# A change to a kernel

A Trainium2 kernel in Tile for eight cores. Each change is traced through the code before it is run; then its result is given, and at the end why.

## The inputs

From the reference program:

~~~python
kernel_name = 'mk_cond_resid_d4_seqx_r2_9fddeb'
~~~

The reference program's inputs, by name, type and shape, before any split over the cores:

~~~text
x: bfloat16 [4, 1024, 512]
cond_1024: bfloat16 [4, 512]
L1_cond_Wx: bfloat16 [512, 2048]
L1_cond_Wh: bfloat16 [512, 2048]
L1_cond_b: bfloat16 [2048]
L2_cond_W_f: bfloat16 [512, 512]
L2_cond_b_f: bfloat16 [512]
L2_cond_W_i: bfloat16 [512, 512]
L2_cond_b_i: bfloat16 [512]
L2_cond_W_h: bfloat16 [512, 512]
L2_cond_b_h: bfloat16 [512]
L3_cond_Wx: bfloat16 [512, 2048]
L3_cond_Wh: bfloat16 [512, 2048]
L3_cond_b: bfloat16 [2048]
~~~

## The kernel

This version passes the check below.

~~~python
from concourse import mybir
import concourse.bass as bass
from concourse.masks import make_identity
from concourse.replica_groups import get_cc_xor_peer_info
ACT = mybir.ActivationFunctionType
OP = mybir.AluOpType
AX = mybir.AxisListType
BF = mybir.dt.bfloat16
F32 = mybir.dt.float32
SWEEPS = 3
T = 128
BLOCKS = ((0, 128), (128, 128), (256, 128), (384, 128))
PAIRS = ((0, 128), (128, 128))
LAST_PAIRS = ((0, 64), (64, 64), (128, 64), (192, 64))
NL = len(LAST_PAIRS)
NX = 2 * (SWEEPS + 1)
POOL, SP = mybir.EngineType.Pool, mybir.EngineType.SP
CHIP_ARMS = 128
GATES = (0, 3, 1, 2)
def input_shard_spec():
    return {}
def prefix_tree(eng, v, keep=lambda i: i):
    s = 1
    while s < 1024:
        a, c = v[:, 2 * s - 1::2 * s], v[:, s - 1::2 * s]
        keep(eng.tensor_tensor(out=a, in0=a, in1=c, op=OP.add))
        s *= 2
    s = 256
    while s >= 1:
        a, c = v[:, 3 * s - 1::2 * s], v[:, 2 * s - 1:1024 - s:2 * s]
        keep(eng.tensor_tensor(out=a, in0=a, in1=c, op=OP.add))
        s //= 2
def sequential(tc, ins, out):
    nc = tc.nc
    x, cond = ins["x"], ins["cond_1024"]
    with tc.sbuf_pool(name="seq", bufs=1) as sb, tc.psum_pool(name="seq_ps", bufs=2) as ps:
        ident = sb.tile([128, 128], BF, name="s_ident")
        make_identity(nc, ident[:])
        iota = sb.tile([128, 1024], F32, name="s_iota")
        nc.gpsimd.iota(iota[:], pattern=[[1, 1024]], base=0, channel_multiplier=0, allow_small_or_imprecise_dtypes=True)
        ones = sb.tile([128, 1024], F32, name="s_ones")
        nc.vector.memset(ones[:], 1.0)
        rows = sb.tile([128, 128], BF, name="s_rows")
        nc.vector.memset(rows[:], 0.0)
        nc.sync.dma_start(out=rows[0:16, :], in_=cond.rearrange("b (k p) -> (b k) p", p=128))
        nc.sync.dma_start(out=rows[16:32, :], in_=ins["L1_cond_b"].rearrange("(k p) -> k p", p=128))
        nc.sync.dma_start(out=rows[32:48, :], in_=ins["L3_cond_b"].rearrange("(k p) -> k p", p=128))
        for g, nm in enumerate(("L2_cond_b_f", "L2_cond_b_i", "L2_cond_b_h")):
            nc.sync.dma_start(out=rows[48 + 4 * g:52 + 4 * g, :], in_=ins[nm].rearrange("(k p) -> k p", p=128))
        vec = sb.tile([128, 64], F32, name="s_vec")
        pv = ps.tile([128, 1024], BF, name="s_pt")
        nc.tensor.transpose(pv[:, 0:128], rows[:], ident[:])
        nc.vector.tensor_copy(vec[:], pv[:, 0:64])
        h0 = vec[:, 0:16].rearrange("p (b k) -> p k b", k=4)
        X = sb.tile([128, 4, 4, 1024], BF, name="s_X")
        def batch(k, b):
            return X[:, k, bass.ds(b, 1), :].rearrange("p o t -> p (o t)")
        with tc.For_i(0, 4) as b:
            xs = sb.tile([128, 8, 512], BF, name="s_xs")
            nc.sync.dma_start(out=xs[:], in_=x[bass.ds(b, 1)].rearrange("o (c p) d -> p (o c) d", p=128))
            rv = sb.tile([128, 4], F32, name="s_rv")
            nc.vector.tensor_copy(rv[:], vec[:, bass.ds(b * 4, 4)])
            for k in range(4):
                pt = ps.tile([128, 1024], BF, name="s_pt")
                for t in range(8):
                    nc.tensor.transpose(pt[:, t * 128:(t + 1) * 128], xs[:, t, k * 128:(k + 1) * 128], ident[:])
                ax = sb.tile([128, 1024], F32, name="s_f0")
                pi = sb.tile([128, 1024], F32, name="s_f1")
                cum = sb.tile([128, 1024], F32, name="s_f2")
                st = sb.tile([128, 4], F32, name="s_st")
                nc.scalar.activation(ax[:], pt[:], ACT.Abs, accum_out=st[:, 0:1])
                nc.vector.reciprocal(st[:, 0:1], st[:, 0:1])
                nc.vector.tensor_scalar(out=st[:, 0:1], in0=st[:, 0:1], scalar1=2.0, scalar2=None, op0=OP.mult)
                nc.scalar.activation(pi[:], ax[:], ACT.Exp, scale=st[:, 0:1], accum_out=st[:, 1:2])
                nc.vector.reciprocal(st[:, 1:2], st[:, 1:2])
                prefix_tree(nc.vector, pi[:])
                nc.vector.tensor_scalar(out=cum[:], in0=pi[:], scalar1=st[:, 1:2], scalar2=0.001, op0=OP.mult, op1=OP.add)
                nc.vector.tensor_scalar(out=pi[:], in0=cum[:], scalar1=rv[:, k:k + 1], scalar2=0.0, op0=OP.is_le, op1=OP.add, accum_out=st[:, 2:3])
                nc.vector.scalar_tensor_tensor(out=pi[:], in0=iota[:], scalar=st[:, 2:3], in1=ax[:], op0=OP.is_equal, op1=OP.mult, accum_out=st[:, 3:4])
                nc.vector.tensor_scalar(out=ax[:], in0=ax[:], scalar1=st[:, 3:4], scalar2=1.0, op0=OP.is_ge, op1=OP.add)
                nc.vector.tensor_tensor(out=batch(k, b), in0=pt[:], in1=ax[:], op=OP.mult)
        def lstm(layer, bias):
            Wx = sb.tile([128, 4, 2048], BF, name="s_Wx")
            Wh = sb.tile([128, 4, 2048], BF, name="s_Wh")
            nc.sync.dma_start(out=Wx[:], in_=ins[layer + "_cond_Wx"][:, :].rearrange("(k p) n -> p k n", p=128))
            nc.sync.dma_start(out=Wh[:], in_=ins[layer + "_cond_Wh"][:, :].rearrange("(k p) n -> p k n", p=128))
            h = sb.tile([128, 4, 4], BF, name="s_h")
            c = sb.tile([128, 4, 4], F32, name="s_c")
            nc.vector.tensor_copy(h[:], h0)
            nc.vector.memset(c[:], 0.0)
            with tc.For_i(0, 1024) as t:
                xt = sb.tile([128, 4, 4], BF, name="s_xt")
                nc.vector.tensor_copy(xt[:].unsqueeze(3), X[:, :, :, bass.ds(t, 1)])
                p = ps.tile([128, 16, 4], F32, name="s_pg")
                for M in range(16):
                    for k in range(4):
                        nc.tensor.matmul(p[:, M], Wx[:, k, M * 128:(M + 1) * 128], xt[:, k], start=(k == 0), stop=False)
                    for k in range(4):
                        nc.tensor.matmul(p[:, M], Wh[:, k, M * 128:(M + 1) * 128], h[:, k], start=False, stop=(k == 3))
                a = sb.tile([128, 16, 4], F32, name="s_a")
                nc.vector.tensor_tensor(out=a[:], in0=p[:], in1=bias.unsqueeze(2).to_broadcast([128, 16, 4]), op=OP.add)
                nc.scalar.activation(a[:, 0:12], a[:, 0:12], ACT.Sigmoid)
                nc.scalar.activation(a[:, 12:16], a[:, 12:16], ACT.Tanh)
                u = sb.tile([128, 4, 4], F32, name="s_u")
                nc.vector.tensor_tensor(out=u[:], in0=a[:, 0:4], in1=a[:, 12:16], op=OP.mult)
                nc.vector.tensor_tensor(out=c[:], in0=a[:, 4:8], in1=c[:], op=OP.mult)
                nc.vector.tensor_tensor(out=c[:], in0=c[:], in1=u[:], op=OP.add)
                nc.scalar.activation(u[:], c[:], ACT.Tanh)
                nc.vector.tensor_tensor(out=h[:], in0=a[:, 8:12], in1=u[:], op=OP.mult)
                nc.vector.tensor_tensor(out=X[:, :, :, bass.ds(t, 1)], in0=xt[:].unsqueeze(3), in1=h[:].unsqueeze(3), op=OP.add)
        lstm("L1", vec[:, 16:32])
        w2 = sb.tile([128, 4, 3, 512], BF, name="s_w2")
        for g, nm in enumerate(("L2_cond_W_f", "L2_cond_W_i", "L2_cond_W_h")):
            w2r = sb.tile([128, 4, 512], BF, name="s_w2r")
            nc.sync.dma_start(out=w2r[:], in_=ins[nm][:, :].rearrange("(m p) d -> p m d", p=128))
            for k in range(4):
                pt = ps.tile([128, 1024], BF, name="s_pt")
                for m in range(4):
                    nc.tensor.transpose(pt[:, m * 128:(m + 1) * 128], w2r[:, m, k * 128:(k + 1) * 128], ident[:])
                nc.vector.tensor_copy(w2[:, k, g], pt[:, 0:512])
        eps = sb.tile([128, 1], F32, name="s_eps")
        nc.vector.memset(eps[:], 1e-8)
        hid = sb.tile([128, 4, 1024], F32, name="s_hid")
        with tc.For_i(0, 4) as b:
            xb = sb.tile([128, 4, 1024], BF, name="s_xb")
            hb = sb.tile([128, 4], F32, name="s_rv")
            nc.vector.tensor_copy(hb[:], vec[:, bass.ds(b * 4, 4)])
            for k in range(4):
                nc.vector.tensor_copy(xb[:, k], batch(k, b))
            for m in range(4):
                f = sb.tile([128, 1024], F32, name="s_f0")
                i_ = sb.tile([128, 1024], F32, name="s_f1")
                n = sb.tile([128, 1024], F32, name="s_f2")
                s = sb.tile([128, 1024], F32, name="s_f3")
                for c in range(2):
                    sl = slice(c * 512, (c + 1) * 512)
                    for g in range(3):
                        p = ps.tile([128, 512], F32, name="s_p2")
                        for k in range(4):
                            nc.tensor.matmul(p[:], w2[:, k, g, m * 128:(m + 1) * 128], xb[:, k, sl], start=(k == 0), stop=(k == 3))
                        nc.scalar.activation((f, i_, n)[g][:, sl], p[:], ACT.Identity if g == 2 else ACT.Sigmoid, bias=vec[:, 48 + 4 * g + m:49 + 4 * g + m])
                nc.vector.scalar_tensor_tensor(out=s[:], in0=f[:], scalar=eps[:], in1=i_[:], op0=OP.add, op1=OP.add)
                nc.vector.reciprocal(s[:], s[:])
                nc.vector.tensor_tensor(out=f[:], in0=f[:], in1=s[:], op=OP.mult)
                nc.vector.tensor_tensor(out=i_[:], in0=i_[:], in1=s[:], op=OP.mult)
                nc.vector.tensor_tensor(out=n[:], in0=n[:], in1=i_[:], op=OP.mult)
                nc.vector.tensor_scalar(out=f[:], in0=f[:], scalar1=eps[:], scalar2=None, op0=OP.add)
                nc.vector.tensor_tensor_scan(out=s[:, ::-1], data0=f[:, ::-1], data1=ones[:], initial=1.0, op0=OP.mult, op1=OP.mult)
                nc.vector.tensor_tensor(out=n[:], in0=n[:], in1=s[:], op=OP.mult)
                nc.vector.tensor_tensor_scan(out=s[:], data0=ones[:], data1=n[:], initial=0.0, op0=OP.mult, op1=OP.add)
                nc.vector.tensor_tensor_scan(out=i_[:], data0=f[:], data1=ones[:], initial=1.0, op0=OP.mult, op1=OP.mult)
                nc.vector.scalar_tensor_tensor(out=hid[:, m], in0=i_[:], scalar=hb[:, m:m + 1], in1=s[:], op0=OP.mult, op1=OP.add)
            for m in range(4):
                nc.vector.tensor_tensor(out=batch(m, b), in0=xb[:, m], in1=hid[:, m], op=OP.add)
        lstm("L3", vec[:, 32:48])
        with tc.For_i(0, 4) as b:
            xs = sb.tile([128, 8, 512], BF, name="s_xs")
            xb = sb.tile([128, 4, 1024], BF, name="s_xb")
            for k in range(4):
                nc.vector.tensor_copy(xb[:, k], batch(k, b))
            for t in range(8):
                pt = ps.tile([128, 1024], BF, name="s_pt")
                for k in range(4):
                    nc.tensor.transpose(pt[:, k * 128:(k + 1) * 128], xb[:, k, t * 128:(t + 1) * 128], ident[:])
                nc.scalar.activation(xs[:, t], pt[:, 0:512], ACT.Copy)
            nc.sync.dma_start(out=out[bass.ds(b, 1)].rearrange("o (c p) d -> p (o c) d", p=128), in_=xs[:])
def kernel(tc, ins, outs):
    nc = tc.nc
    x, cond = ins["x"], ins["cond_1024"]
    out = outs[0]
    pid = nc.partition_id()
    half = nc.snap(pid % 2)
    b = nc.snap(pid // 2)
    partner = nc.snap(b * 2 + (1 - half))
    groups = [list(range(8))]
    with tc.sbuf_pool(name="sb", bufs=1) as sb, tc.psum_pool(name="ps", bufs=8) as ps:
        def psum(shape, dt=F32):
            t = ps.tile([128, 1024 // (1 if dt == BF else 2)], dt, name="pst", tag="g")
            n = 1
            for s in shape[1:]:
                n *= s
            ap = t[:, 0:n]
            if len(shape) == 3:
                ap = ap.rearrange("p (a b) -> p a b", a=shape[1])
            return ap
        xd = sb.tile([128, 8, 256], BF, name="xd", tag="xd")
        xt = sb.tile([128, 4, 512], BF, name="xt", tag="xt")
        rows = sb.tile([128, 128], BF, name="rows")
        nc.sync.dma_start(
            out=xd[:],
            in_=x[bass.ds(b, 1), :, bass.ds(half * 256, 256)].rearrange("o (c p) d -> p (o c) d", p=128),
        )
        nc.sync.dma_start(
            out=xt[:],
            in_=x[bass.ds(b, 1), bass.ds(half * 512, 512), :].rearrange("o (c p) d -> p (o c) d", p=128),
        )
        nc.vector.memset(rows[:], 0.0)
        nc.sync.dma_start(out=rows[0:4, :], in_=cond[bass.ds(b, 1), :].rearrange("o (k p) -> (o k) p", p=128))
        nc.sync.dma_start(out=rows[4:6, :], in_=cond[bass.ds(b, 1), bass.ds(half * 256, 256)].rearrange("o (k p) -> (o k) p", p=128))
        nc.sync.dma_start(out=rows[6:22, :], in_=ins["L1_cond_b"].rearrange("(k p) -> k p", p=128))
        rows2 = sb.tile([128, 128], BF, name="rows2")
        nc.vector.memset(rows2[:], 0.0)
        W = {}
        for nm in ("L1_cond_Wx", "L1_cond_Wh"):
            W[nm] = sb.tile([128, 4, 2048], BF, name=nm, tag=nm[3:])
            nc.sync.dma_start(out=W[nm][:], in_=ins[nm][:, :].rearrange("(k p) n -> p k n", p=128))
            if nm == "L1_cond_Wx":
                nc.sync.dma_start(out=rows2[0:16, :], in_=ins["L3_cond_b"].rearrange("(k p) -> k p", p=128))
                for g, nm2 in enumerate(("L2_cond_b_f", "L2_cond_b_i", "L2_cond_b_h")):
                    nc.sync.dma_start(out=rows2[16 + 4 * g:20 + 4 * g, :], in_=ins[nm2].rearrange("(k p) -> k p", p=128))
                w2raw = sb.tile([128, 3, 4, 512], BF, name="w2raw", tag="w2raw")
                for g, nm2 in enumerate(("L2_cond_W_f", "L2_cond_W_i", "L2_cond_W_h")):
                    nc.sync.dma_start(out=w2raw[:, g], in_=ins[nm2][:, :].rearrange("(m p) d -> p m d", p=128))
        ident = sb.tile([128, 128], BF, name="ident")
        make_identity(nc, ident[:])
        iota = sb.tile([128, 1024], F32, name="iota", tag="u_all")
        nc.gpsimd.iota(iota[:], pattern=[[1, 1024]], base=0, channel_multiplier=0, allow_small_or_imprecise_dtypes=True)
        row = sb.tile([128, 1], F32, name="row")
        nc.gpsimd.iota(row[:], pattern=[[0, 1]], base=0, channel_multiplier=1, allow_small_or_imprecise_dtypes=True)
        tri = sb.tile([128, 512], BF, name="tri")
        nc.vector.tensor_scalar(out=tri[:], in0=iota[:, 0:512], scalar1=row[:], scalar2=None, op0=OP.is_ge)
        ones = sb.tile([128, 1024], F32, name="ones")
        nc.vector.memset(ones[:], 1.0)
        eps = sb.tile([128, 1], F32, name="eps")
        nc.vector.memset(eps[:], 1e-8)
        first8 = sb.tile([128, 8], F32, name="first8")
        nc.vector.memset(first8[:], 0.0)
        nc.vector.memset(first8[:, 0:1], 1.0)
        is0 = sb.tile([128, 1], F32, name="is0")
        nc.vector.tensor_copy(is0[:], first8[:, bass.ds(pid, 1)])
        chk = [sb.tile([128, 3 * NL + 2], F32, name=f"chk{i}") for i in range(2)]
        for t in chk:
            nc.vector.memset(t[:], 0.0)
        okay = [sb.tile([128, 1], F32, name=f"okay{i}") for i in range(2)]
        ok_all = sb.tile([128, 8, 1], F32, name="ok_all")
        bad = sb.tile([128, 1], mybir.dt.int32, name="bad")
        c01 = sb.tile([128, 2], F32, name="c01")
        nc.vector.memset(c01[:, 0:1], 0.0)
        nc.vector.memset(c01[:, 1:2], 1.0)
        odd = sb.tile([128, 1], F32, name="odd")
        nc.vector.tensor_copy(odd[:], c01[:, bass.ds(half, 1)])
        even = sb.tile([128, 1], F32, name="even")
        nc.vector.tensor_scalar(out=even[:], in0=odd[:], scalar1=-1.0, scalar2=1.0, op0=OP.mult, op1=OP.add)
        thr_in = sb.tile([128, 2], F32, name="thr_in")
        thr_all = sb.tile([128, 8, 2], F32, name="thr_all")
        l2_in = sb.tile([128, 8], F32, name="l2_in")
        l2_all = sb.tile([128, 8, 8], F32, name="l2_all")
        bnd_in = sb.tile([128, NX, 8], F32, name="bnd_in")
        bnd_all = [sb.tile([128, 8, 8], F32, name=f"bnd_all{i}") for i in range(NX)]
        osb = [sb.tile([128, 512], BF, name=f"osb{i}") for i in range(NL)]
        obuf = [sb.tile([128, 7, 512], BF, name=f"oall{i}") for i in range(4)]
        oall = [t[:] for t in obuf]
        shared = [thr_all[:], l2_all[:], ok_all[:]] + [t[:] for t in obuf] + [t[:] for t in bnd_all]
        with tc.collective(replica_groups=groups, shared_outs=shared, sems=NX + 3 + NL) as cc:
            sems = list(cc.sems)
            def bcast(dst, src, sem):
                return cc.remote_dma_broadcast_einops(dst, src, remote_sem=sem, repeat="R p f -> S p R f")
            def warm(n, src):
                p = psum([128, 512])
                for _ in range(n):
                    nc.tensor.matmul(p, ident[:], src, start=True, stop=True)
            ax = sb.tile([128, 2, 1024], F32, name="ax", tag="big0")
            pi = sb.tile([128, 2, 1024], F32, name="pi", tag="big1")
            cum = sb.tile([128, 4112], F32, name="cum", tag="c")[:, 0:2048].rearrange("p (a b) -> p a b", a=2)
            s1 = sb.tile([128, 2], F32, name="s1")
            sc = sb.tile([128, 2], F32, name="sc")
            Ssum = sb.tile([128, 2], F32, name="Ssum")
            idx = sb.tile([128, 2], F32, name="idx")
            keep = tc.keep_in_program_order
            def choose(j):
                v = pi[:, j]
                keep(nc.vector.tensor_scalar(out=cum[:, j], in0=v, scalar1=Ssum[:, j:j + 1], scalar2=0.001, op0=OP.mult, op1=OP.add))
                keep(nc.vector.tensor_scalar(out=v, in0=cum[:, j], scalar1=rv[:, j:j + 1], scalar2=0.0, op0=OP.is_le, op1=OP.add, accum_out=idx[:, j:j + 1]))
                keep(nc.vector.scalar_tensor_tensor(out=v, in0=iota[:], scalar=idx[:, j:j + 1], in1=ax[:, j], op0=OP.is_equal, op1=OP.mult, accum_out=thr_in[:, j:j + 1]))
            for j in (1, 0):
                pt = psum([128, 1024], BF)
                for t in range(8):
                    nc.tensor.transpose(pt[:, t * 128:(t + 1) * 128], xd[:, t, j * 128:(j + 1) * 128], ident[:])
                nc.scalar.activation(ax[:, j], pt, ACT.Abs, accum_out=s1[:, j:j + 1])
                nc.vector.reciprocal(sc[:, j:j + 1], s1[:, j:j + 1])
                nc.vector.tensor_scalar(out=sc[:, j:j + 1], in0=sc[:, j:j + 1], scalar1=2.0, scalar2=None, op0=OP.mult)
            pv = psum([128, 128], BF)
            nc.tensor.transpose(pv, rows[:], ident[:])
            vec = sb.tile([128, 32], F32, name="vec")
            nc.vector.tensor_copy(vec[:], pv[:, 0:32])
            h0 = vec[:, 0:4]
            rv = vec[:, 4:6]
            bias1 = vec[:, 6:22]
            base8 = sb.tile([128, 8], F32, name="base8")
            nc.vector.memset(base8[:], 0.0)
            nc.vector.tensor_scalar(out=base8[:, 0:4], in0=h0, scalar1=even[:], scalar2=None, op0=OP.mult)
            nc.scalar.activation(pi[:, 1], ax[:, 1], ACT.Exp, scale=sc[:, 1:2], accum_out=Ssum[:, 1:2])
            prefix_tree(nc.gpsimd, pi[:, 1], keep)
            nc.scalar.activation(pi[:, 0], ax[:, 0], ACT.Exp, scale=sc[:, 0:1], accum_out=Ssum[:, 0:1])
            keep(nc.vector.reciprocal(Ssum[:], Ssum[:]))
            prefix_tree(nc.vector, pi[:, 0], keep)
            choose(0)
            choose(1)
            inc = bcast(thr_all[:], thr_in[:], sems[NX])
            xTa = sb.tile([128, 8, 512], BF, name="xTa", tag="xTa")
            xT, xa = xTa[:, 0:4], xTa[:, 4:8]
            for k in range(4):
                pt = psum([128, 512], BF)
                for t in range(4):
                    nc.tensor.transpose(pt[:, t * 128:(t + 1) * 128], xt[:, t, k * 128:(k + 1) * 128], ident[:])
                nc.scalar.activation(xa[:, k], pt, ACT.Abs)
                nc.scalar.activation(xT[:, k], pt, ACT.Copy)
            pv = psum([128, 128], BF)
            nc.tensor.transpose(pv, rows2[:], ident[:])
            vec2 = sb.tile([128, 32], F32, name="vec2")
            nc.scalar.activation(vec2[:], pv[:, 0:32], ACT.Copy)
            bias3 = vec2[:, 0:16]
            bf_, bi_, bh_ = vec2[:, 16:20], vec2[:, 20:24], vec2[:, 24:28]
            w2 = sb.tile([128, 4, 3, 512], BF, name="w2")
            for g in range(3):
                for k in range(4):
                    pt = psum([128, 512], BF)
                    for m in range(4):
                        nc.tensor.transpose(pt[:, m * 128:(m + 1) * 128], w2raw[:, g, m, k * 128:(k + 1) * 128], ident[:])
                    nc.scalar.activation(w2[:, k, g], pt, ACT.Copy)
            for j in range(2):
                spare = sb.tile([128, 512], BF, name="spare", tag="dh", bufs=2)
                nc.scalar.activation(spare[:], pi[:, j, 0:512], ACT.Copy)
                warm(9 if j == 0 else 4, spare[:])
            cc.wait_inc(sems[NX], inc, acquire=[thr_all[:]])
            thr = sb.tile([128, 4], F32, name="thr")
            nc.vector.tensor_copy(thr[:].rearrange("p (a b) -> p a b", a=2), thr_all[:, bass.ds(b * 2, 2), :])
            X = sb.tile([128, 4, 512], BF, name="X")
            for lo, n in reversed(BLOCKS):
                sl = slice(lo, lo + n)
                for k in range(4):
                    nc.vector.tensor_scalar(out=xa[:, k, sl], in0=xa[:, k, sl], scalar1=thr[:, k:k + 1], scalar2=1.0, op0=OP.is_ge, op1=OP.add)
                nc.vector.tensor_tensor(out=X[:, :, sl], in0=xT[:, :, sl], in1=xa[:, :, sl], op=OP.mult)
            xw = sb.tile([128, 16, 512], BF, name="xw")
            u_all = sb.tile([128, 4, 512], BF, name="u_all", tag="u_all")
            f_all = sb.tile([128, 4, 512], BF, name="f_all", tag="xd")
            o_all = sb.tile([128, 4, 512], BF, name="o_all", tag="xt")
            h_even = [sb.tile([128, 4, 256], BF, name=f"h_even{i}") for i in range(2)]
            h_odd = sb.tile([128, 4, 2, 130], BF, name="h_odd")
            cbuf = sb.tile([128, 2, 4, 514], F32, name="cbuf", tag="c")
            nc.vector.memset(bnd_in[:], 0.0)
            def lstm(Wx, Wh, bias, x0, stats, finish=None, meanwhile=None):
                changed, squares, done = [], [], []
                nc.vector.memset(h_odd[:, :, :, 0:1], 0.0)
                halves = [(S, r) for S in range(1, SWEEPS + 1) for r in (1, 0)]
                units = [(0, None, B, lo, n) for B, (lo, n) in reversed(list(enumerate(BLOCKS)))]
                for S, r in halves:
                    for B, (lo, n) in reversed(list(enumerate(LAST_PAIRS if (S, r) == halves[-1] else PAIRS))):
                        units.append((S, r, B, lo, n))
                def is_last(S, r):
                    return (S, r) == halves[-1]
                def own(S, r, lo, n):
                    return slice(lo, lo + n) if S == 0 else slice(2 * lo + r, 2 * (lo + n) + r - 1, 2)
                def span(S, lo, n):
                    return (lo, n) if S == 0 else (2 * lo, 2 * n)
                def c_bufs(S, r):
                    i = 0 if S == 0 else 1 + halves.index((S, r))
                    return cbuf[:, (i + 1) % 2], cbuf[:, i % 2]
                def change(S, B, lo, n):
                    old = h_even[S % 2][:, :, lo:lo + n]
                    new = o_all[:, :, 2 * lo:2 * (lo + n):2] if S == SWEEPS else h_even[(S + 1) % 2][:, :, lo:lo + n]
                    dh = sb.tile([128, 4, T], BF, name="dh", bufs=2)[:, :, 0:n]
                    tail = S == SWEEPS and finish is not None and B < 2
                    keep((nc.vector if tail else nc.gpsimd).tensor_tensor(out=dh, in0=new, in1=old, op=OP.subtract))
                    col = NL * (S - SWEEPS + 1) + B
                    def square():
                        sq = sb.tile([128, 4, T], BF, name="sq", bufs=2)[:, :, 0:n]
                        if tail:
                            keep(nc.vector.scalar_tensor_tensor(out=sq, in0=dh, scalar=1.0, in1=dh, op0=OP.mult, op1=OP.mult, accum_out=stats[:, col:col + 1]))
                        else:
                            keep(nc.scalar.activation(sq, dh, ACT.Square, accum_out=stats[:, col:col + 1]))
                        if S < SWEEPS:
                            keep(nc.scalar.activation(sq, new, ACT.Square, accum_out=stats[:, 2 * NL + B:2 * NL + B + 1]))
                    squares.append(square)
                def run_checks():
                    while squares:
                        squares.pop(0)()
                    while changed:
                        change(*changed.pop(0))
                def ends_changed():
                    cp, cn = c_bufs(*halves[-1])
                    ends = slice(129, 514, 128)
                    dc = sb.tile([128, 4, 4], F32, name="dc", bufs=2)
                    keep(nc.vector.tensor_tensor(out=dc[:], in0=cn[:, :, ends], in1=cp[:, :, ends], op=OP.subtract))
                    keep(nc.vector.scalar_tensor_tensor(out=dc[:], in0=dc[:], scalar=1.0, in1=dc[:], op0=OP.mult, op1=OP.mult, accum_out=stats[:, 3 * NL:3 * NL + 1]))
                    keep(nc.vector.scalar_tensor_tensor(out=dc[:], in0=cn[:, :, ends], scalar=1.0, in1=cn[:, :, ends], op0=OP.mult, op1=OP.mult, accum_out=stats[:, 3 * NL + 1:3 * NL + 2]))
                def gate(S, r, B, lo, n, g):
                    on_pe = S > 0 and (g >= 2 or is_last(S, r))
                    ts = own(S, r, lo, n)
                    p = psum([128, 4, n])
                    if S > 0:
                        bk = lo // 128
                        moving = (lambda k: h_even[S % 2][:, k, lo:lo + n]) if r == 1 else (lambda k: h_odd[:, k, bk, lo - 128 * bk:lo - 128 * bk + n])
                    for m in range(4):
                        M = g * 4 + m
                        if on_pe:
                            nc.tensor.matmul(p[:, m], ident[:], xw[:, M, ts], start=True, stop=False)
                        for k in range(4):
                            if S == 0:
                                nc.tensor.matmul(p[:, m], Wx[:, k, M * 128:(M + 1) * 128], X[:, k, lo:lo + n], start=(k == 0), stop=(k == 3))
                            else:
                                nc.tensor.matmul(p[:, m], Wh[:, k, M * 128:(M + 1) * 128], moving(k), start=(k == 0 and not on_pe), stop=(k == 3))
                    xws = xw[:, g * 4:g * 4 + 4, ts]
                    fn = ACT.Tanh if g == 3 else ACT.Sigmoid
                    if g == 1:
                        gtile = f_all[:, :, ts]
                    elif g == 2 and S == SWEEPS:
                        gtile = o_all[:, :, ts]
                    else:
                        gtile = sb.tile([128, 4, T], BF, name=f"gate{g}", bufs=2)[:, :, 0:n]
                    if S == 0:
                        keep(nc.vector.tensor_tensor(out=xws, in0=p, in1=bias[:, g * 4:g * 4 + 4].unsqueeze(2).to_broadcast([128, 4, n]), op=OP.add))
                        if g == 2:
                            gtile, xws = gtile[:, :, 0:n // 2], xws[:, :, 0::2]
                        keep(nc.scalar.activation(gtile, xws, fn))
                    else:
                        if not on_pe:
                            keep(nc.vector.tensor_tensor(out=p, in0=p, in1=xws, op=OP.add))
                        keep(nc.scalar.activation(gtile, p, fn))
                    return gtile
                def scans(ms, S, r, B, lo, n, o):
                    cp, cn = c_bufs(S, r)
                    t, nt = span(S, lo, n)
                    for m in ms:
                        init = cp[:, m, t + 1:t + 2] if S > 0 else 0.0
                        keep(nc.vector.tensor_tensor_scan(out=cn[:, m, t + 2:t + 2 + nt], data0=f_all[:, m, t:t + nt], data1=u_all[:, m, t:t + nt], initial=init, op0=OP.mult, op1=OP.add))
                def squash(S, r, B, lo, n, o):
                    cn = c_bufs(S, r)[1]
                    t, nt = span(S, lo, n)
                    if S == 0:
                        src = cn[:, :, t + 2:t + 2 + nt:2]
                    elif is_last(S, r):
                        src = cn[:, :, t + 2:t + 2 + nt]
                    else:
                        src = cn[:, :, t + 2 + r:t + 2 + nt:2]
                    tch = sb.tile([128, 4, T], BF, name="tch", bufs=2)[:, :, 0:src.shape[2]]
                    keep(nc.scalar.activation(tch, src, ACT.Tanh))
                    return tch
                def exchange(xi, cn, h):
                    if h is not None:
                        keep(nc.gpsimd.tensor_copy(bnd_in[:, xi, 0:4].unsqueeze(2), h))
                    keep(nc.gpsimd.tensor_copy(bnd_in[:, xi, 4:8].unsqueeze(2), cn[:, :, 513:514]))
                    bcast(bnd_all[xi][:], bnd_in[:, xi], sems[xi])
                def receive(xi):
                    cc.wait_inc(sems[xi], 16, acquire=[bnd_all[xi][:]])
                    st = sb.tile([128, 8], F32, name="st", bufs=2)
                    keep(nc.vector.scalar_tensor_tensor(
                        out=st[:].unsqueeze(1), in0=bnd_all[xi][:, bass.ds(partner, 1), :], scalar=odd[:], in1=base8[:].unsqueeze(1), op0=OP.mult, op1=OP.add))
                    keep(nc.vector.tensor_copy(h_odd[:, :, 0, 0:1], st[:, 0:4].unsqueeze(2)))
                    keep(nc.vector.tensor_copy(cbuf[:, :, :, 1:2], st[:, 4:8].unsqueeze(1).unsqueeze(3).to_broadcast([128, 2, 4, 1])))
                def output(tch, S, r, B, lo, n, o):
                    cn = c_bufs(S, r)[1]
                    t, nt = span(S, lo, n)
                    if S == 0:
                        keep(nc.vector.tensor_tensor(out=h_even[1][:, :, lo // 2:(lo + n) // 2], in0=o, in1=tch, op=OP.mult))
                        if B == 3:
                            exchange(x0, cn, None)
                    elif r == 1:
                        bk = lo // 128
                        keep(nc.vector.tensor_tensor(out=h_odd[:, :, bk, 1:129], in0=o, in1=tch, op=OP.mult))
                        if bk == 1:
                            exchange(x0 + S, cn, h_odd[:, :, 1, 128:129])
                    elif not is_last(S, r):
                        keep(nc.vector.tensor_tensor(out=h_even[(S + 1) % 2][:, :, lo:lo + n], in0=o, in1=tch, op=OP.mult))
                    else:
                        ts = slice(t, t + nt)
                        keep(nc.vector.tensor_tensor(out=o_all[:, :, ts], in0=o_all[:, :, ts], in1=tch, op=OP.mult))
                        keep(nc.vector.tensor_tensor(out=X[:, :, ts], in0=X[:, :, ts], in1=o_all[:, :, ts], op=OP.add))
                    if r == 0 and S >= SWEEPS - 1:
                        changed.append((S, B, lo, n))
                prev = None
                for S, r, B, lo, n in units:
                    if prev is not None:
                        scans((0, 1), *prev)
                    i_ = gate(S, r, B, lo, n, 0)
                    if prev is not None:
                        scans((2, 3), *prev)
                    g_ = gate(S, r, B, lo, n, 3)
                    if prev is not None:
                        tch = squash(*prev)
                    eng = nc.vector if is_last(S, r) and B == 0 else nc.gpsimd
                    keep(eng.tensor_tensor(out=u_all[:, :, own(S, r, lo, n)], in0=i_, in1=g_, op=OP.mult))
                    f_ = gate(S, r, B, lo, n, 1)
                    if prev is not None:
                        output(tch, *prev)
                    while done:
                        finish(done.pop())
                    o_ = gate(S, r, B, lo, n, 2)
                    if S > 0 and lo == 128 and r == 0:
                        receive(x0 + S)
                    elif (S, r, lo) == (1, 1, 0):
                        receive(x0)
                    elif r == 0 and lo == 0 and S < SWEEPS:
                        keep(nc.gpsimd.tensor_copy(h_odd[:, :, 1, 0:1], h_odd[:, :, 0, 128:129]))
                    run_checks()
                    prev = (S, r, B, lo, n, o_)
                    if is_last(S, r) and finish is not None and B < NL - 1:
                        done.append(B + 1)
                scans(range(4), *prev)
                if meanwhile is not None:
                    meanwhile()
                output(squash(*prev), *prev)
                if finish is not None:
                    while done:
                        finish(done.pop())
                    finish(0)
                def last_checks():
                    run_checks()
                    run_checks()
                    ends_changed()
                return last_checks
            def converged(stats, okay):
                nl = 3 * NL
                p = psum([128, 20])
                nc.tensor.matmul(p[:, 0:nl + 2], ones[:, 0:128], stats[:, 0:nl + 2], start=True, stop=True)
                d = sb.tile([128, 16], F32, name="d", bufs=2)
                keep(nc.vector.tensor_reduce(out=d[:, 0:3], in_=p[:, 0:nl].rearrange("p (a b) -> p a b", a=3), axis=AX.X, op=OP.add))
                keep(nc.vector.tensor_copy(d[:, 3:5], p[:, nl:nl + 2]))
                D3, D4, H3, DC, C = (d[:, i:i + 1] for i in range(5))
                keep(nc.vector.scalar_tensor_tensor(out=d[:, 8:9], in0=H3, scalar=2.0 ** -12, in1=D4, op0=OP.mult, op1=OP.is_ge))
                keep(nc.vector.scalar_tensor_tensor(out=d[:, 9:10], in0=H3, scalar=2.0 ** -16, in1=D4, op0=OP.mult, op1=OP.is_ge))
                keep(nc.vector.scalar_tensor_tensor(out=d[:, 12:13], in0=D4, scalar=2.0 ** 18, in1=D4, op0=OP.mult, op1=OP.mult))
                keep(nc.vector.scalar_tensor_tensor(out=d[:, 10:11], in0=D3, scalar=H3, in1=d[:, 12:13], op0=OP.mult, op1=OP.is_ge))
                keep(nc.vector.scalar_tensor_tensor(out=d[:, 11:12], in0=C, scalar=2.0 ** -12, in1=DC, op0=OP.mult, op1=OP.is_ge))
                keep(nc.vector.tensor_tensor(out=d[:, 9:10], in0=d[:, 9:10], in1=d[:, 10:11], op=OP.max))
                keep(nc.vector.tensor_tensor(out=d[:, 8:9], in0=d[:, 8:9], in1=d[:, 11:12], op=OP.mult))
                keep(nc.vector.tensor_tensor(out=okay[:], in0=d[:, 8:9], in1=d[:, 9:10], op=OP.mult))
            def load3(nm):
                W[nm] = sb.tile([128, 4, 2048], BF, name=nm, tag=nm[3:])
                nc.sync.dma_start(out=W[nm][:], in_=ins[nm][:, :].rearrange("(k p) n -> p k n", p=128))
            fgs, igs, infos, parts = {}, {}, {}, {}
            def proj(g, m, sl=slice(0, 512)):
                p = parts.pop((g, m), None)
                if p is None:
                    p = psum([128, 512])
                for k in range(4):
                    nc.tensor.matmul(p[:, sl], w2[:, k, g, m * 128:(m + 1) * 128], X[:, k, sl], start=(k == 0), stop=(k == 3))
                return p
            def l2tile(nm, tag):
                return sb.tile([128, 512], F32, name=nm, tag=tag, bufs=2)
            def fi(g, m, sl):
                tiles, bias = ((fgs, bf_), (igs, bi_))[g]
                if m not in tiles:
                    tiles[m] = l2tile("fg", f"gate{m % 2}") if g == 0 else l2tile("ig", f"gate{2 + m % 2}")
                p = proj(g, m, sl)
                if sl.start > 0:
                    parts[g, m] = p
                keep(nc.scalar.activation(tiles[m][:, sl], p[:, sl], ACT.Sigmoid, bias=bias[:, m:m + 1]))
            FIRST, REST = slice(128, 512), slice(0, 128)
            last_checks = lstm(W["L1_cond_Wx"], W["L1_cond_Wh"], bias1, 0, chk[0], meanwhile=lambda: fi(0, 0, FIRST))
            Q = sb.tile([128, 4, 512], F32, name="Q", tag="big0")
            Pc = sb.tile([128, 4, 512], F32, name="Pc", tag="big1")
            gs = sb.tile([128, 4, 512], F32, name="gs", tag="xTa")
            suf4 = sb.tile([128, 4, 512], F32, name="suf4", tag="w2raw")
            fi(1, 0, FIRST)
            def inverse0(sl):
                keep(nc.vector.scalar_tensor_tensor(out=gs[:, 0, sl], in0=fgs[0][:, sl], scalar=eps[:], in1=igs[0][:, sl], op0=OP.add, op1=OP.add))
                keep(nc.vector.reciprocal(gs[:, 0, sl], gs[:, 0, sl]))
            inverse0(FIRST)
            fi(0, 1, FIRST)
            fi(1, 1, FIRST)
            fi(0, 0, REST)
            fi(1, 0, REST)
            inverse0(REST)
            fi(0, 1, REST)
            fi(1, 1, REST)
            keep(nc.gpsimd.tensor_tensor(out=gs[:, 1], in0=fgs[1][:], in1=igs[1][:], op=OP.add))
            for m in (2, 3):
                fi(0, m, slice(0, 512))
                fi(1, m, slice(0, 512))
                keep(nc.gpsimd.tensor_tensor(out=gs[:, m], in0=fgs[m][:], in1=igs[m][:], op=OP.add))
            load3("L3_cond_Wx")
            load3("L3_cond_Wh")
            def ratio(m):
                keep(nc.vector.tensor_tensor(out=fgs[m][:], in0=fgs[m][:], in1=gs[:, m], op=OP.mult))
                if m == 0:
                    keep(nc.vector.tensor_scalar(out=fgs[m][:], in0=fgs[m][:], scalar1=eps[:], scalar2=None, op0=OP.add))
                else:
                    keep(nc.scalar.activation(fgs[m][:], fgs[m][:], ACT.Identity, bias=eps[:]))
            def info(m):
                infos[m] = l2tile("info", "tch" if m % 2 else "u")
                keep(nc.vector.scalar_tensor_tensor(out=infos[m][:], in0=proj(2, m), scalar=bh_[:, m:m + 1], in1=igs[m][:], op0=OP.add, op1=OP.mult))
            sums = {}
            def products(m, between=None):
                suf = suf4[:, m]
                keep(nc.vector.tensor_tensor_scan(out=suf[:, ::-1], data0=fgs[m][:, ::-1], data1=ones[:, 0:512], initial=1.0, op0=OP.mult, op1=OP.mult))
                keep(nc.vector.tensor_tensor_scan(out=Pc[:, m], data0=fgs[m][:], data1=ones[:, 0:512], initial=1.0, op0=OP.mult, op1=OP.mult))
                if between is not None:
                    between(m)
                keep(nc.gpsimd.tensor_tensor(out=infos[m][:], in0=infos[m][:], in1=gs[:, m], op=OP.mult))
                keep(nc.gpsimd.tensor_tensor(out=infos[m][:], in0=suf, in1=infos[m][:], op=OP.mult))
                keep(nc.gpsimd.tensor_copy(l2_in[:, m:m + 1], suf[:, 0:1]))
                terms = sb.tile([128, 512], BF, name="terms", tag=f"terms{m % 2}")
                keep(nc.scalar.activation(terms[:], infos[m][:], ACT.Copy, accum_out=l2_in[:, 4 + m:5 + m]))
                return terms
            def running_sums(m, terms):
                pt = psum([128, 512], BF)
                for c in range(4):
                    nc.tensor.transpose(pt[:, c * 128:(c + 1) * 128], terms[:, c * 128:(c + 1) * 128], ident[:])
                tt = sb.tile([128, 512], BF, name="tt", tag="sq", bufs=2)
                keep(nc.scalar.activation(tt[:], pt, ACT.Copy))
                sums[m] = psum([128, 512])
                for c in range(4):
                    nc.tensor.matmul(sums[m][:, c * 128:], tt[:, c * 128:(c + 1) * 128], tri[:, 0:512 - c * 128], start=(c == 0), stop=(c == 3))
            keep(nc.scalar.activation(gs[:, 1:4], gs[:, 1:4], ACT.Ln, bias=eps[:]))
            for m in range(1, 4):
                keep(nc.scalar.activation(gs[:, m], gs[:, m], ACT.Exp, scale=-1.0))
            last_checks()
            ratio(0)
            terms = {0: products(0, info)}
            for m in range(1, 4):
                info(m)
            for m in range(1, 4):
                ratio(m)
            for m in range(1, 4):
                terms[m] = products(m)
                running_sums(m - 1, terms[m - 1])
                warm(3, terms[m - 1][:])
            inc = bcast(l2_all[:], l2_in[:], sems[NX + 1])
            running_sums(3, terms[3])
            warm(3, terms[3][:])
            converged(chk[0], okay[0])
            cc.wait_inc(sems[NX + 1], inc, acquire=[l2_all[:]])
            pq = sb.tile([128, 8], F32, name="pq")
            nc.vector.tensor_copy(pq[:].unsqueeze(1), l2_all[:, bass.ds(partner, 1), :])
            al = sb.tile([128, 4], F32, name="al")
            be = sb.tile([128, 4], F32, name="be")
            ga = sb.tile([128, 4], F32, name="ga")
            nc.vector.tensor_scalar(out=al[:], in0=pq[:, 0:4], scalar1=even[:], scalar2=odd[:], op0=OP.mult, op1=OP.add)
            nc.vector.scalar_tensor_tensor(out=be[:], in0=pq[:, 4:8], scalar=odd[:], in1=l2_in[:, 0:4], op0=OP.mult, op1=OP.mult)
            nc.vector.tensor_scalar(out=ga[:], in0=pq[:, 0:4], scalar1=odd[:], scalar2=even[:], op0=OP.mult, op1=OP.add)
            nc.vector.tensor_tensor(out=ga[:], in0=ga[:], in1=h0, op=OP.mult)
            for sl in (slice(384, 512), slice(0, 384)):
                for m in range(4):
                    nc.scalar.activation(Pc[:, m, sl], Pc[:, m, sl], ACT.Identity, scale=ga[:, m:m + 1], bias=be[:, m:m + 1])
                    nc.vector.scalar_tensor_tensor(out=Q[:, m, sl], in0=sums[m][:, sl], scalar=al[:, m:m + 1], in1=X[:, m, sl], op0=OP.mult, op1=OP.add)
                    nc.vector.tensor_tensor(out=X[:, m, sl], in0=Q[:, m, sl], in1=Pc[:, m, sl], op=OP.add)
            def finish(B):
                lo, n = (2 * v for v in LAST_PAIRS[B])
                pt = psum([128, 512], BF)
                for k in range(4):
                    nc.tensor.transpose(pt[0:n, k * 128:(k + 1) * 128], X[:, k, lo:lo + n], ident[:])
                mine, every = osb[B][0:n], oall[B]
                nc.scalar.activation(mine, pt[0:n], ACT.Copy)
                sem = sems[NX + 2 + B]
                rows_out = out.rearrange("b (h r) d -> r (b h) d", h=2)[lo:lo + n]
                for arm in tc.SwitchCoreId([POOL, SP], n=CHIP_ARMS):
                    rank = arm.logical % 8
                    if rank == 0:
                        cc.wait_entry_barrier(synchronizes=[every])
                        nc.sync.dma_start(out=rows_out[:, 0], in_=mine)
                        inc = sum(bin(get_cc_xor_peer_info(arm.logical + q, xor_bit=q).peer_dma_mask).count("1") for q in range(1, 8))
                        cc.wait_inc(sem, inc, acquire=[every])
                        nc.sync.dma_start(out=rows_out[:, 1:8], in_=every)
                    else:
                        to = get_cc_xor_peer_info(arm.logical, xor_bit=rank)
                        cc.remote_dma(
                            every[:, rank - 1], mine, remote_sem=sem,
                            pid=to.peer_pid, routing_id=to.peer_routing_id, dma_engine_mask=to.peer_dma_mask,
                        )
            lstm(W["L3_cond_Wx"], W["L3_cond_Wh"], bias3, SWEEPS + 1, chk[1], finish)()
            converged(chk[1], okay[1])
            nc.vector.tensor_tensor(out=okay[1][:], in0=okay[0][:], in1=okay[1][:], op=OP.mult)
            inc = bcast(ok_all[:], okay[1][:], sems[NX + 2 + NL])
            cc.wait_inc(sems[NX + 2 + NL], inc, acquire=[ok_all[:]])
            nc.vector.tensor_reduce(out=okay[0][:], in_=ok_all[:].rearrange("p a b -> p b a"), axis=AX.X, op=OP.min)
            nc.vector.scalar_tensor_tensor(out=bad[:], in0=okay[0][:], scalar=0.5, in1=is0[:], op0=OP.is_lt, op1=OP.mult)
            redo = nc.values_load(bad[0:1, 0:1], min_val=0, max_val=1)
    with tc.If(redo > 0):
        sequential(tc, ins, out)
~~~

## The check

Each version is built for the chip and then run in the instruction-level simulator with its race detector on. The run must end, and the outputs must be finite and agree with the reference within bounds. A version can fail by a data race, a semaphore race, a deadlock, NaN or inf, wrong values, a read of memory that it has not written, or a refusal by the build. The simulator fills memory that was never written with NaN and refuses most reads of bytes that still belong to an earlier tile. Tile gives a tile its slot at its first write; tiles of one tag take their slots in the order in which the code first writes them, while other ready work may be reordered; a deadlock over slots is found when the kernel is built.

## Change 1, to the kernel above

~~~diff
--- before.py
+++ after.py
@@ -339,7 +339,7 @@
             h_odd = sb.tile([128, 4, 2, 130], BF, name="h_odd")
             cbuf = sb.tile([128, 2, 4, 514], F32, name="cbuf", tag="c")
             nc.vector.memset(bnd_in[:], 0.0)
-            def lstm(Wx, Wh, bias, x0, stats, finish=None, meanwhile=None):
+            def lstm(Wx, Wh, bias, x0, stats, finish=None, meanwhile=None, aside=None):
                 changed, squares, done = [], [], []
                 nc.vector.memset(h_odd[:, :, :, 0:1], 0.0)
                 halves = [(S, r) for S in range(1, SWEEPS + 1) for r in (1, 0)]
@@ -493,6 +493,8 @@
                     elif r == 0 and lo == 0 and S < SWEEPS:
                         keep(nc.gpsimd.tensor_copy(h_odd[:, :, 1, 0:1], h_odd[:, :, 0, 128:129]))
                     run_checks()
+                    if aside is not None and (S, r, B) == (1, 1, 1):
+                        aside()
                     prev = (S, r, B, lo, n, o_)
                     if is_last(S, r) and finish is not None and B < NL - 1:
                         done.append(B + 1)
@@ -578,19 +580,19 @@
                 else:
                     keep(nc.scalar.activation(fgs[m][:], fgs[m][:], ACT.Identity, bias=eps[:]))
             def info(m):
-                infos[m] = l2tile("info", "tch" if m % 2 else "u")
+                infos[m] = sb.tile([128, 512], F32, name="info", tag=f"info{m}")
                 keep(nc.vector.scalar_tensor_tensor(out=infos[m][:], in0=proj(2, m), scalar=bh_[:, m:m + 1], in1=igs[m][:], op0=OP.add, op1=OP.mult))
             sums = {}
-            def products(m, between=None):
+            def inputs(m):
+                keep(nc.gpsimd.tensor_tensor(out=infos[m][:], in0=infos[m][:], in1=gs[:, m], op=OP.mult))
+            def products(m):
                 suf = suf4[:, m]
+                eng = nc.vector if m == 3 else nc.gpsimd
                 keep(nc.vector.tensor_tensor_scan(out=suf[:, ::-1], data0=fgs[m][:, ::-1], data1=ones[:, 0:512], initial=1.0, op0=OP.mult, op1=OP.mult))
+                keep(eng.tensor_tensor(out=infos[m][:], in0=suf, in1=infos[m][:], op=OP.mult))
                 keep(nc.vector.tensor_tensor_scan(out=Pc[:, m], data0=fgs[m][:], data1=ones[:, 0:512], initial=1.0, op0=OP.mult, op1=OP.mult))
-                if between is not None:
-                    between(m)
-                keep(nc.gpsimd.tensor_tensor(out=infos[m][:], in0=infos[m][:], in1=gs[:, m], op=OP.mult))
-                keep(nc.gpsimd.tensor_tensor(out=infos[m][:], in0=suf, in1=infos[m][:], op=OP.mult))
                 keep(nc.gpsimd.tensor_copy(l2_in[:, m:m + 1], suf[:, 0:1]))
-                terms = sb.tile([128, 512], BF, name="terms", tag=f"terms{m % 2}")
+                terms = sb.tile([128, 512], BF, name="terms", tag=f"terms{m}")
                 keep(nc.scalar.activation(terms[:], infos[m][:], ACT.Copy, accum_out=l2_in[:, 4 + m:5 + m]))
                 return terms
             def running_sums(m, terms):
@@ -607,19 +609,22 @@
                 keep(nc.scalar.activation(gs[:, m], gs[:, m], ACT.Exp, scale=-1.0))
             last_checks()
             ratio(0)
-            terms = {0: products(0, info)}
+            info(0)
+            inputs(0)
+            terms = {0: products(0)}
             for m in range(1, 4):
                 info(m)
+                inputs(m)
+            warm(8, terms[0][:])
             for m in range(1, 4):
                 ratio(m)
             for m in range(1, 4):
                 terms[m] = products(m)
                 running_sums(m - 1, terms[m - 1])
-                warm(3, terms[m - 1][:])
+                warm(4, terms[m - 1][:])
             inc = bcast(l2_all[:], l2_in[:], sems[NX + 1])
             running_sums(3, terms[3])
-            warm(3, terms[3][:])
-            converged(chk[0], okay[0])
+            warm(4, terms[3][:])
             cc.wait_inc(sems[NX + 1], inc, acquire=[l2_all[:]])
             pq = sb.tile([128, 8], F32, name="pq")
             nc.vector.tensor_copy(pq[:].unsqueeze(1), l2_all[:, bass.ds(partner, 1), :])
@@ -658,7 +663,7 @@
                             every[:, rank - 1], mine, remote_sem=sem,
                             pid=to.peer_pid, routing_id=to.peer_routing_id, dma_engine_mask=to.peer_dma_mask,
                         )
-            lstm(W["L3_cond_Wx"], W["L3_cond_Wh"], bias3, SWEEPS + 1, chk[1], finish)()
+            lstm(W["L3_cond_Wx"], W["L3_cond_Wh"], bias3, SWEEPS + 1, chk[1], finish, aside=lambda: converged(chk[0], okay[0]))()
             converged(chk[1], okay[1])
             nc.vector.tensor_tensor(out=okay[1][:], in0=okay[0][:], in1=okay[1][:], op=OP.mult)
             inc = bcast(ok_all[:], okay[1][:], sems[NX + 2 + NL])
~~~

### Trace

1. Hunks in order.
 - `lstm` gains `aside=None`.
 - After `run_checks()`, `aside()` runs at unit `(S, r, B) == (1, 1, 1)`.
 - `info` takes a single-slot tag `info{m}` instead of `tch`/`u` with two slots.
 - `inputs(m)` is new: a GpSimd multiply of `infos[m]` by `gs[:, m]`.
 - `products` loses `between`, moves the suffix multiply ahead of the `Pc` scan, uses VectorE for m = 3, and takes tags `terms0..3` instead of `terms0..1`.
 - The calling sequence gets `info(0)`, `inputs`, `warm(8, …)`, and `warm(4, …)` for `warm(3, …)`.
 - `converged(chk[0], okay[0])` moves from before the `l2_all` wait into the second `lstm` as `aside`.

2. `aside`. Units of S = 1, r = 1 run over `reversed(PAIRS)`, so B = 1 (lo 128) comes first, then B = 0. The pair (1, 1, 1) occurs once, so `okay[0]` is written once. The first `lstm` passes no `aside`. In the second, `converged` reads `chk[0]`, filled by the first `lstm` and by `last_checks()`, all earlier in program order. The second `lstm` writes `chk[1]`. `okay[0]` is next read in `in0=okay[0][:], in1=okay[1][:]`, after that `lstm`. Every byte is written before it is read, under the same name.

3. PSUM in `aside`. `psum([128, 20])` takes one slot of tag `g` out of 8, one bank each. Could it wait for ever? Its matmul needs only `ones` and `chk[0]`, and its readers are two VectorE operations straight after. At that point the gate tiles `p` already written have their readers earlier in the code. No earlier instruction waits on `converged`, so no cycle forms.

4. `info` and `inputs`. `infos[m]` is written by VectorE from `proj(2, m)` in PSUM, `bh_` and `igs[m]`. `parts` holds only keys (0, m) and (1, m), so `proj(2, m)` takes a fresh bank. Then `inputs` multiplies by `gs[:, m]`, with both operands in SBUF, legal for GpSimd. `gs[:, 0]` holds the reciprocal from `inverse0`, and `gs[:, 1:4]` has passed `Ln` and `Exp` before `last_checks()`. Each `inputs(m)` is called once, before `products(m)`: m = 0 first, then 1, 2, 3. The product info · gs · suf has the same factors as before.

5. `products`. `suf` is written by the reversed scan before the multiply reads it. With m = 3, `eng` is VectorE with inputs `suf4` and `infos`, both SBUF and both starting at partition 0, so the quadrant hazard that the Trainium skill's VectorE page describes does not arise. It needs no GpSimd result beyond `inputs(3)`, issued much earlier, which Tile orders through `infos[3]`. The `Pc` scan reads `fgs[m]`, which the multiply leaves alone. `terms` and the accumulator column `4 + m` keep their order.

6. Suspicion: do the added warm matmuls exhaust PSUM? `sums[0..3]` hold up to four banks until the X update. A `warm` bank has no reader and is released after its matmuls, and each `pt` bank is released after its copy. Four banks remain for turnover. The source `terms[0]` now has its own slot. Closed.

7. Removed wait neighbours. `converged` stood before `cc.wait_inc(sems[NX + 1], …)`, which acquires only `l2_all`. The removed lines carry no increment on that semaphore. The broadcast still reads `l2_in` after all four `products`. Closed.

8. Space change. Tag `u` loses 2 × 2048 = 4096 bytes, having no other user. Tag `tch` falls from 2 × 2048 to 2 × 1024, because `lstm`'s own tile is 4 × 128 × 2 bytes: minus 2048. The four info tags add 4 × 2048 = 8192. `terms2` and `terms3` add 2048. Net growth is 4096 bytes per partition. Is that within the limit?

9. The total before the change, per partition, small tiles rounded to 32 bytes:
 - `xd` 4096, `xt` 4096, `rows` + `rows2` 512: 8704.
 - `cond_Wx` and `cond_Wh` 32768: 41472. `w2raw` 12288: 53760.
 - `ident` 256, `u_all` 4096, `tri` 1024, `ones` 4096: 63232.
 - small constants, check and exchange tiles, including `bnd_all` 2048: about 3168: 66400.
 - `osb` 4096, `obuf` 4 × 7168 = 28672: 99168.
 - `big0`, `big1` 16384: 115552. `c` 16448: 132000. Four small sums 128: 132128.
 - `xTa` 8192, `vec`, `base8`, `vec2` 288, `w2` 12288: 152896.
 - `dh` 2048, `sq` 2048, `thr` 32, `X` 4096: 161120.
 - `xw` 16384, `h_even` 4096, `h_odd` 2080: 183680.
 - `gate0..3`, each 2 × 2048 because `fg`/`ig` share them: 16384: 200064.
 - `tch` 4096, `u` 4096, `terms` 2048: 210304.
 - `st`, `dc`, `d`, `pq`, `al`, `be`, `ga` about 448: 210752.

10. The Trainium skill's SBUF page gives 224 KiB active less a 16 KiB descriptor scratch on trn2, about 208 KiB, which is 229376 − 16384 = 212992 bytes. The passing kernel leaves about 2240 bytes. After the change the total is 210752 + 4096 = 214848, which is 1856 bytes over. The excess exceeds any plausible rounding of the small tiles: all tiles under 512 bytes, `bnd_all` aside, come to roughly 2.5 KiB, and their unpadded size is still most of that. The seq pool plays no part, since it is opened after `sb` closes.

11. Could some growth be shared? Each `info{m}` and `terms{m}` is its own tag in the one pool `sb` with `bufs=1`, and without `offset=` slots are shared only within a tag. No tag among the large ones is freed to compensate; `u` and `tch` are already counted. The overflow therefore stands.

12. Weighing. Dataflow, PSUM turnover, semaphores and ordering all close. The riskiest access is the late `converged` read of `chk[0]`, closed by `last_checks()` ahead of it. What remains is allocation, met at build on every schedule: `tag=f"info{m}"` with `tag=f"terms{m}"` pushes the pool past 208 KiB. The doubt left is whether the usable limit is exactly 212992 bytes, given that the page says about. The forecast is a build refusal for lack of SBUF space.

Verdict before the run: the build refuses it (chance of passing: 27 in 100).

### Result

The version was refused by the build.

~~~text
ValueError: Not enough space for pool "sb" with 209.8125 kb per partition, max_allocated=0 in MemoryType.SB. There was 207.8740234375 kb per partition left
Pool allocated at kernel.py:196
~~~

## Trying a fix

Step 10 found this fault: pool "sb" needs 209.8125 KiB against the 207.8740234375 KiB left, 1985 bytes over. `tag=f"info{m}"` and `tag=f"terms{m}"` bring the growth. `dh` and `tch` each hold two idle slots of 1024 bytes, exactly one `terms` tile each.

~~~diff
--- before.py
+++ after.py
@@ -593,5 +593,5 @@
                 keep(nc.vector.tensor_tensor_scan(out=Pc[:, m], data0=fgs[m][:], data1=ones[:, 0:512], initial=1.0, op0=OP.mult, op1=OP.mult))
                 keep(nc.gpsimd.tensor_copy(l2_in[:, m:m + 1], suf[:, 0:1]))
-                terms = sb.tile([128, 512], BF, name="terms", tag=f"terms{m}")
+                terms = sb.tile([128, 512], BF, name="terms", tag=("dh", "tch")[m // 2], bufs=2)
                 keep(nc.scalar.activation(terms[:], infos[m][:], ACT.Copy, accum_out=l2_in[:, 4 + m:5 + m]))
                 return terms
~~~

Four tags of 1024 bytes vanish, so the pool needs 205.8125 KiB and fits, while the four `terms` tiles still have separate slots. The new risk is slot reuse: the first layer's `dh` and `tch` readers end with `last_checks()` and `output`, before `products`, and the transposes and warm matmuls precede the second `lstm` without depending on it. No cycle over slots appears. A second fault hidden by the build refusal is the remaining doubt. Chance of passing: 88 in 100.

The patched version passed the check.

The run confirms that the pool fits with the four `terms` tiles in the slots of `dh` and `tch`, and that no fault lay behind the refusal in the check; the patched version was not run on a chip. The patch cures the fault and keeps four separate slots. It gives up their freedom from the `lstm` tiles, whose slots they now share. Moving only `terms[2]` and `terms[3]` to `tch` would also fit by count, untested.

## Why change 1 failed

The rule is that a pool's tags must together fit the space left per partition. The message gives that limit. Without `offset=`, slots are shared only within one tag, so a tag per index costs its full size even while other tags' slots lie idle. Before the change, two slots each of `u` and `tch` held all four info tiles, and `terms{m % 2}` held the four `terms` tiles in two, which left 2111 bytes to spare.

On a chip. The build refuses this version, so no program exists and nothing reaches a chip.

The trace in hindsight. The trace's forecast was right, and steps 8 to 10 decided it: their total of 214848 bytes is exactly what the build asked for.

Step 10 used the nominal limit "212992 bytes"; the true one is 212863, which is 129 lower. Hence "leaves about 2240 bytes" should be 2111, and "1856 bytes over" should be 1985. The finding is unaffected, and the doubt in step 12 over the usable limit is settled.

Step 2 says that `okay[0]` is "written once". That holds for `converged(chk[0], okay[0])` alone: the `tensor_reduce` after the `ok_all` wait writes `okay[0]` again. That write comes after the read beside `okay[1]`, so the finding of step 2 does not change.

The first run stopped at the build and so did not test steps 2 to 7. The patched version keeps the moved `converged`, the reordered `products` and the added warm matmuls, and it passed, which agrees with those steps as far as the check reaches.

To carry over. When tiles move from a shared multi-slot tag to one tag per index, add the new slots, subtract only what the old tag really shrinks by, and compare the total with the remaining space in bytes. Where slots of the right size are already counted in the pool and idle at that point, as those of `dh` and `tch` are here, the tiles can live there, provided that the earlier readers finish without waiting on the new tiles, and the readers of the new tiles finish without waiting on a later tile that needs their slot.
